# A change to a kernel

A Trainium2 kernel in raw Bass. Each change is traced through the code before it is run; then its result is given, and at the end why.

## The inputs

From the reference program:

~~~python
kernel_name = 'mk_gnn_resnorm_d4_gnn_r32_eda0b3'
~~~

The reference program's inputs, by name, type and shape:

~~~text
x: float32 [3125, 64]
src: int32 [100000]
dst: int32 [100000]
edge_attr_16: float32 [100000, 16]
edge_attr_64: float32 [100000, 64]
edge_attr_9: float32 [100000, 9]
edge_type_64: int32 [100000]
edge_weight1: float32 [100000, 1]
L0_gnn_W_l: float32 [64, 64]
L0_gnn_b_l: float32 [64]
L0_gnn_W_r: float32 [64, 64]
L0_gnn_b_r: float32 [64]
L0_gnn_W_e: float32 [16, 64]
L0_gnn_att: float32 [4, 16]
L0_gnn_bias: float32 [64]
L0_gnn_gamma: float32 [64]
L0_gnn_beta: float32 [64]
L1_gnn_Wq: float32 [64, 128]
L1_gnn_Cqk: float32 [64, 9, 128]
L1_gnn_Cv: float32 [64, 9, 128]
L1_gnn_k_w1: float32 [64, 64]
L1_gnn_k_b1: float32 [64]
L1_gnn_k_w2: float32 [64, 128]
L1_gnn_k_b2: float32 [128]
L1_gnn_v_w1: float32 [64, 64]
L1_gnn_v_b1: float32 [64]
L1_gnn_v_w2: float32 [64, 128]
L1_gnn_v_b2: float32 [128]
L1_gnn_W_out: float32 [128, 64]
L1_gnn_W_self: float32 [64, 64]
L1_gnn_gamma: float32 [64]
L1_gnn_beta: float32 [64]
L2_gnn_Wq: float32 [64, 64]
L2_gnn_bq: float32 [64]
L2_gnn_Wk: float32 [64, 64]
L2_gnn_bk: float32 [64]
L2_gnn_Wv: float32 [64, 64]
L2_gnn_bv: float32 [64]
L2_gnn_Wo: float32 [64, 64]
L2_gnn_bo: float32 [64]
L2_gnn_Wf: float32 [64, 64]
L2_gnn_bf: float32 [64]
L2_gnn_gamma: float32 [64]
L2_gnn_beta: float32 [64]
L3_gnn_basis: float32 [64, 64, 64]
L3_gnn_comp: float32 [64, 64]
L3_gnn_bias: float32 [64]
L3_gnn_res_w: float32 [64, 64]
L3_gnn_res_b: float32 [64]
L3_gnn_gamma: float32 [64]
L3_gnn_beta: float32 [64]
~~~

## The kernel

This version passes the check below. Parts that the changes do not touch are left out, as marked.

~~~python
import concourse.bass as bass
from concourse import mybir
from contextlib import ExitStack
F32 = mybir.dt.float32
I32 = mybir.dt.int32
BF16 = mybir.dt.bfloat16
F32R = mybir.dt.float32r
ALU = mybir.AluOpType
ACT = mybir.ActivationFunctionType
AX = mybir.AxisListType
NODES, EDGES, D = 3125, 100000, 64
P = 128
# ... lines 13 to 15 left out
C = 8
J = 784
NCH = J // C
EPAD = P * J
RELS = 64
SH = 9
CH = 16
# ... lines 23 to 27 left out
assert NP * K == NODES and NCH % 2 == 0 and EPAD >= EDGES
# ... lines 29 to 39 left out
def graph_kernel(nc, x, dst_shifted, src, ea16, ea64t, ea9, etype, ew, w64, we, cfix, w2, b1, b2, wout, vecs, basis,
# ... lines 41 to 60 left out
    with top:
# ... lines 62 to 80 left out
        SC = [sb(f"SC{b}", [P, 136, 1 + C]) for b in range(2)]
        MS = [sb(f"MS{b}", [P, 8, 1 + C]) for b in range(2)]
        parked = top.enter_context(nc.semaphore("parked"))
# ... lines 84 to 88 left out
        def phase_semaphore(name):
            sem = nc.alloc_semaphore(unique(name))
            open_semaphores.append(sem)
            return sem
# ... lines 93 to 96 left out
        def over_nodes(v, n=NP):
            return v[0:n, :].unsqueeze(1).to_broadcast([n, K, v.shape[1]])
        class Steps:
            def __init__(self, eng, sem, base=0):
                self.eng, self.sem, self.base, self.n = eng, sem, base, 0
            def do(self, ins):
                ins.then_inc(self.sem, 1)
                self.n += 1
                return ins
            def wait(self, back=0):
                self.eng.wait_ge(self.sem, self.base + (self.n - back))
            def then(self, ins):
                self.do(ins)
                self.wait()
        def chunks(eng, step, peeled=2):
            for t in range(peeled):
                step(t, t // 2, t % 2, t == 0, False)
            with eng.Fori(peeled // 2, NCH // 2 - 1) as n:
                step(n * 2, n, 0, False, False)
                step(n * 2 + 1, n, 1, False, False)
            step(NCH - 2, NCH // 2 - 1, 0, False, False)
            step(NCH - 1, NCH // 2 - 1, 1, False, True)
        def wait(eng, sem, value):
            if not isinstance(value, int) or value > 0:
                eng.wait_ge(sem, value)
                if eng is nc.sync and not isinstance(value, int):
                    eng.sem_inc(parked, 1)
# ... lines 124 to 133 left out
        with ExitStack() as ctx:
# ... lines 135 to 156 left out
            with nc.Block() as block:
                @block.sync
                def _(sp):
# ... lines 160 to 169 left out
                    sp.dma_start(VEC[:, :], vecs.to_broadcast([P, V_ALL])).then_inc(loaded, 16)
                    sp.dma_start(WO_T[:, :], wout).then_inc(loaded, 16)
                    sp.wait_ge(zeroed, 1)
                    def blank_spread(pieces):
                        for a in pieces:
                            sp.dma_start(spread.rearrange("(p a m) f -> p a (m f)", a=BLANKS, m=56)[:, a, :]
                                         .rearrange("p (r f) -> p r f", r=4),
                                         ZERO[:, :].unsqueeze(1).to_broadcast([P, 4, 14 * 64]))\
# ... lines 178 to 184 left out
                    for l in range(4):
                        sp.dma_start(carry_tabs[l].rearrange("(p k) f -> p k f", k=K),
                                     NULL[:, sum(ROW[:l]):sum(ROW[:l + 1])].unsqueeze(1)
                                     .to_broadcast([P, K, ROW[l]])).then_inc(carries_nulled, 16)
# ... lines 189 to 213 left out
                def _(v):
                    st = Steps(v, dve)
# ... lines 216 to 219 left out
                    nc.vector.tensor_tensor(FD[:, :, :], IDENT[:, :].unsqueeze(2).to_broadcast([P, P, 2]),
                                            FIRSTS[:, :].unsqueeze(1).to_broadcast([P, P, 2]), ALU.mult)\
                      .then_inc(diagonal, 1)
                    v.wait_ge(firsts_out, 1)
                    for half in range(2):
                        ks = slice(13 * half, 13 * half + 13)
                        below = CMP[:, 0:13 * SEGS].rearrange("p (k q) -> p k q", q=SEGS)
                        st.then(nc.vector.tensor_tensor(below,
                                                        FB[:, 0:SEGS].unsqueeze(1).to_broadcast([P, 13, SEGS]),
                                                        TH[:, ks].unsqueeze(2).to_broadcast([P, 13, SEGS]),
# ... lines 230 to 233 left out
                    st.do(nc.vector.tensor_tensor(SAME[:, :], DSTX[:, 0, :], DSTX[:, 1, :], ALU.is_equal))
                    st.do(nc.vector.tensor_tensor(ST[:, 5, 0:1], DSTX[:, 0, 0:1], DSTX[:, 0, J - 1:J],
                                                  ALU.is_equal))
                    st.wait()
                    st.do(nc.vector.tensor_scalar(BREAK[:, :], SAME[:, :], -1.0, -NEG, ALU.add, ALU.mult))
                    st.then(nc.vector.tensor_tensor(ST[:, 5, 0:1], ST[:, 5, 0:1], SAME[:, 0:1], ALU.mult))
                    st.do(nc.vector.tensor_scalar(PASS[:, :], ST[:, 5, 0:1], -1.0, -NEG, ALU.add, ALU.mult))
# ... lines 241 to 244 left out
                    for part, (k0, k1) in enumerate(PARTS):
                        v.wait_ge(seg_in[part], 16 * (k1 - k0))
                        below = CMP[:, 0:(k1 - k0) * SEG].rearrange("p (k q) -> p k q", q=SEG)
                        st.then(nc.vector.tensor_tensor(below, GS[:, k0:k1, :],
                                                        TH[:, k0:k1].unsqueeze(2).to_broadcast([P, k1 - k0, SEG]),
# ... lines 250 to 253 left out
                    st.do(nc.vector.tensor_tensor(HAS[:, :], ST[:, 2, 1:KT], ST[:, 2, 0:K], ALU.is_gt))
                    st.do(nc.vector.tensor_scalar(END_AT[:, :], ST[:, 2, 1:KT], -float(SEG + 2), 0.0, ALU.add,
                                                  ALU.max))
                    st.do(nc.vector.tensor_copy(FIRST_DST[:, :], DSTX[:, 0, 0:1]))
# ... lines 258 to 261 left out
                    st.do(nc.vector.tensor_scalar(START_AT[:, :], ST[:, 3, 0:K], float(EPAD), None, ALU.add))
# ... lines 263 to 279 left out
        def project(weights, n_out, biases, tables, keep, spread_at=None, spread_tab=spread, width=64):
            per = 512 // n_out
            units = [(k, min(per, K - k)) for k in range(0, K, per)]
            with ExitStack() as ctx:
# ... lines 284 to 292 left out
                with nc.Block() as block:
# ... lines 294 to 318 left out
                    def _(v):
                        for u, (k0, m) in enumerate(units):
                            v.wait_ge(m_done, u + 1)
                            nc.vector.tensor_tensor(
                                TAB[:, k0:k0 + m, :],
                                PO[u % 4][:, 0:m * n_out].rearrange("p (k n) -> p k n", k=m),
                                biases.unsqueeze(1).to_broadcast([P, m, n_out]), ALU.add).then_inc(m_copied, 1)
# ... lines 326 to 357 left out
        def project_relations():
            with ExitStack() as ctx:
# ... lines 360 to 380 left out
                with nc.Block() as block:
# ... lines 382 to 446 left out
                    def _(v):
# ... lines 448 to 457 left out
                        for r in range(4):
                            m = min(8 * r + 8, K) - 8 * r
                            v.wait_ge(res_done, r + 1)
                            nc.vector.tensor_tensor(
                                KEEP[:, 8 * r:8 * r + m, :], PT[r % 2][:, 0:m * 64].rearrange("p (k n) -> p k n", k=m),
                                vec("res_b").unsqueeze(1).to_broadcast([P, m, 64]), ALU.add).then_inc(res_copied, 1)
# ... lines 464 to 485 left out
        def before(n, b):
            return n - (1 - b)
        class Edges:
            def __init__(self, ctx, layer, tables, indices):
                self.layer, self.tables, self.indices = layer, tables, indices
                self.H, self.R = HEADS[layer], SUMS[layer]
                self.FE = self.H * CH
# ... lines 493 to 499 left out
                self.MSG = sb("MSG", [P, R, 1 + C], F32, ctx)
                self.DEC = self.pair("DEC", [P, R, 1 + C])
                self.OUT = self.pair("OUT", [P, C, R + H])
                self.EX = self.pair("EX", [P, 2, H, C])
# ... lines 504 to 506 left out
                self.T1 = sb("T1", [P, C, self.FE], F32, ctx)
                self.idx_in, self.attr_in, self.stored = (
                    [self.sem(f"{name}{b}") for b in range(2)] for name in ("idx_in", "attr_in", "stored"))
                self.rows_in = [[self.sem(f"rows{g}_in{b}") for b in range(2)] for g in range(len(tables))]
                self.ready, self.a_steps, self.b_steps = self.sem("ready"), self.sem("a_steps"), self.sem("b_steps")
                self.args_ready, self.exps_ready = self.sem("args_ready"), self.sem("exps_ready")
                self.decays_ready, self.scanned = self.sem("decays_ready"), self.sem("scanned")
                self.copied_out = self.sem("copied_out")
                if layer in (0, 2):
# ... lines 516 to 518 left out
                    self.HOLD = self.pair("HOLD", [P, 64, 1 + C]) if layer == 0 else self.DEC
                    self.FIRST = sb("FIRST", [P, 64], F32, ctx)
                    self.raw_in = [self.sem(f"raw_in{b}") for b in range(2)]
                    self.raw_turned, self.held, self.expanded = (self.sem("raw_turned"), self.sem("held"),
                                                                 self.sem("expanded"))
                    self.x_steps, self.first_in = self.sem("x_steps"), self.sem("first_in")
            def sem(self, name):
                return phase_semaphore(name)
# ... lines 527 to 530 left out
            def constants(self):
                fills = [(SC[1][:, :, :], 0.0), (MS[1][:, :, :], NEG), (self.BR[:, :, :], NEG)]
                fills += [(self.DEC[b][:, :, :], 0.0) for b in range(2)]
# ... lines 534 to 538 left out
                assert len(fills) == self.N_READY, len(fills)
# ... lines 540 to 547 left out
            def turn(self, act, t, n, b, first):
# ... lines 549 to 555 left out
                else:
                    act.sem_inc(parked, 1)
                    nc.scalar.activation(self.HOLD[b][:, :, 1:1 + C],
                                         SAME[:, bass.ds(t * C, C)].unsqueeze(1).to_broadcast([P, 64, C]),
                                         ACT.Copy).then_inc(self.held, 1)
            def expand(self, v, t, n, b, first):
                st = Steps(v, self.x_steps, t)
                if first:
                    wait(v, self.first_in, 16)
                    before_ = self.FIRST[:, :].unsqueeze(2)
                else:
                    before_ = self.XE[1 - b][:, :, C:C + 1]
                st.do(nc.vector.tensor_copy(self.XI[b][:, :, 0:1], before_))
                st.wait()
                wait(v, self.raw_turned, t + 1)
                if self.layer == 2:
                    wait(v, self.decays_ready, t + 1)
                else:
                    wait(v, self.held, t + 1)
                flat = lambda ap: ap.rearrange("p f j -> p (f j)")
                nc.vector.tensor_tensor_scan(flat(self.XE[b][:, :, :]), flat(self.HOLD[b][:, 0:64, :]),
                                             flat(self.XI[b][:, :, :]), 0.0, ALU.mult, ALU.add)\
                    .then_inc(self.expanded, 1)
                wait(v, self.expanded, t + 1)
            def gathers(self, pool):
                def step(t, n, b, first, last):
                    wait(pool, self.idx_in[b], (n + 1) * (16 * len(self.indices)))
                    if not first:
                        wait(pool, self.scanned, t - 1)
# ... lines 585 to 591 left out
                chunks(pool, step)
# ... lines 593 to 599 left out
            def maxima(self, v, st, t, n, b, first):
                nc_v, H = nc.vector, self.H
                st.do(nc_v.tensor_copy(self.LG[:, :, 0:1], MS[1 - b][:, 0:H, C:C + 1]))
                st.wait()
                if not first:
                    wait(v, self.copied_out, (t - 1) * 2)
                flat = lambda ap: ap.rearrange("p h j -> p (h j)")
                st.then(nc_v.tensor_tensor_scan(flat(MS[b][:, 0:H, :]), flat(self.BR[:, :, :]),
                                                flat(self.LG[:, :, :]), 0.0, ALU.add, ALU.max))
                if not first:
                    wait(v, self.exps_ready, t)
                st.do(nc_v.tensor_tensor(self.ARG[:, 0, :, :], MS[b][:, 0:H, 0:C], MS[b][:, 0:H, 1:1 + C],
# ... lines 612 to 616 left out
            def breaks(self, st, t):
                st.do(nc.vector.tensor_scalar(self.BR[:, :, 1:1 + C],
                                              BREAK[:, bass.ds(t * C, C)].unsqueeze(1)
                                              .to_broadcast([P, self.H, C]), 1.0, None, ALU.mult))
            def sums(self, v, t, n, b, first, rows, weight=None):
                H, FE, R = self.H, self.FE, self.R
                st = Steps(v, self.b_steps, t * (3 if self.weights else 2))
                wait(v, self.decays_ready, (t + 1) * self.n_decays())
                if self.layer == 2:
                    wait(v, self.exps_ready, t + 1)
                if weight is None:
                    w = self.EX[b][:, 1, :, :].unsqueeze(2).to_broadcast([P, H, CH, C])
                    st.do(nc.vector.tensor_tensor(
                        self.MSG[:, 0:FE, 1:1 + C].rearrange("p (h c) j -> p h c j", c=CH),
                        rows.rearrange("p j (h c) -> p h c j", c=CH), w, ALU.mult))
                    st.do(nc.vector.tensor_copy(self.MSG[:, FE:R, 1:1 + C], self.EX[b][:, 1, :, :]))
                else:
                    st.do(nc.vector.tensor_tensor(self.MSG[:, :, 1:1 + C], rows.rearrange("p j f -> p f j"),
                                                  weight.unsqueeze(1).to_broadcast([P, FE, C]), ALU.mult))
                st.do(nc.vector.tensor_copy(self.MSG[:, :, 0:1], SC[1 - b][:, 0:R, C:C + 1]))
                st.wait()
                if not first:
                    wait(v, self.copied_out, (t - 1) * self.n_copies())
                flat = lambda ap: ap.rearrange("p r j -> p (r j)")
                nc.vector.tensor_tensor_scan(flat(SC[b][:, 0:R, :]), flat(self.DEC[b][:, :, :]),
                                             flat(self.MSG[:, :, :]), 0.0, ALU.mult, ALU.add)\
                    .then_inc(self.scanned, 1)
                wait(v, self.scanned, t + 1)
# ... lines 645 to 648 left out
            def factors(self, act, t, n, b, first):
# ... lines 650 to 652 left out
                if not first:
                    wait(act, self.scanned, t - 1)
                if self.running_max:
                    nc.scalar.activation(self.EX[b][:, :, :, :], self.ARG[:, :, :, :], ACT.Exp)\
                      .then_inc(self.exps_ready, 1)
                    wait(act, self.exps_ready, t + 1)
                    decay = self.EX[b][:, 0, :, :]
                    nc.scalar.activation(self.DEC[b][:, 0:FE, 1:1 + C].rearrange("p (h c) j -> p h c j", c=CH),
                                         decay.unsqueeze(2).to_broadcast([P, H, CH, C]), ACT.Copy)\
                      .then_inc(self.decays_ready, 1)
                    nc.scalar.activation(self.DEC[b][:, FE:R, 1:1 + C], decay, ACT.Copy)\
                      .then_inc(self.decays_ready, 1)
                    return
                if self.layer == 2:
                    nc.scalar.activation(self.EX[b][:, 1, :, :], self.ARG[:, 1, :, :], ACT.Exp)\
                      .then_inc(self.exps_ready, 1)
                else:
                    self.same_factors(act, t, b, first)
            def same_factors(self, act, t, b, first):
                if not first:
                    wait(act, self.scanned, t - 1)
                act.sem_inc(parked, 1)
                nc.scalar.activation(self.DEC[b][:, :, 1:1 + C],
                                     SAME[:, bass.ds(t * C, C)].unsqueeze(1).to_broadcast([P, self.R, C]),
                                     ACT.Copy)\
                  .then_inc(self.decays_ready, 1)
            def store_rows(self, act, t, n, b, early):
                R, H = self.R, self.H
                wait(act, self.scanned, t + 1)
                if not early:
                    wait(act, self.stored[b], n * 16)
                nc.scalar.activation(self.OUT[b][:, :, 0:R], SC[b][:, 0:R, 1:1 + C].rearrange("p r j -> p j r"),
                                     ACT.Copy).then_inc(self.copied_out, 1)
                if self.running_max:
                    nc.scalar.activation(self.OUT[b][:, :, R:R + H],
                                         MS[b][:, 0:H, 1:1 + C].rearrange("p r j -> p j r"), ACT.Copy)\
                      .then_inc(self.copied_out, 1)
                wait(act, self.copied_out, (t + 1) * self.n_copies())
                act.dma_start(row_view(scan_tabs[self.layer], t), self.OUT[b][:, :, :])\
                   .then_inc(self.stored[b], 16)
            def drain_stores(self, act):
                for b in range(2):
                    wait(act, self.stored[b], NCH // 2 * 16)
        def edges_0(src_ap):
            with ExitStack() as ctx:
# ... lines 698 to 703 left out
                WKV = e.pair("WKV", [P, C, 256])
# ... lines 705 to 711 left out
                attr_t, attr_c, projected, we_in, cleared = (e.sem("attr_t"), e.sem("attr_c"), e.sem("projected"),
                                                             e.sem("we_in"), e.sem("cleared"))
                proj_used = e.sem("proj_used")
                w_in, w2_blank, b2_steps, b2_in = e.sem("w_in"), e.sem("w2_blank"), e.sem("b2_steps"), e.sem("b2_in")
                ZQ = sb("ZQ", [P, C, 128], F32, ctx)
                zq_ready, spread_q_zeroed = e.sem("zq_ready"), e.sem("spread_q_zeroed")
                eat_in, wkv_stored = ([e.sem(f"{name}{b}") for b in range(2)] for name in ("eat_in", "wkv_stored"))
                hidden, rectified, wkv_done, wkv_out = (e.sem("hidden"), e.sem("rectified"), e.sem("wkv_done"),
                                                        e.sem("wkv_out"))
                with nc.Block() as block:
                    @block.sync
                    def _(sp):
# ... lines 724 to 738 left out
                        def store_weights(t, n, b):
                            wait(sp, wkv_out, t * 4 + 4)
                            sp.dma_start(row_view(wkv_tab, t), WKV[b][:, :, :]).then_inc(wkv_stored[b], 16)
                        def step(t, n, b, first, last):
# ... lines 743 to 752 left out
                            if not isinstance(t, int) or t >= 2:
                                store_weights(t - 2, n - 1, b)
                        chunks(sp, step)
                        for b in range(2):
                            store_weights(NCH - 2 + b, NCH // 2 - 1, b)
                        for b in range(2):
                            wait(sp, wkv_stored[b], NCH // 2 * 16)
                        wait(sp, spread_q_zeroed, NCH * 16)
# ... lines 761 to 769 left out
                    def _(pe):
# ... lines 771 to 793 left out
                        def step(t, n, b, first, last):
# ... lines 795 to 810 left out
                        chunks(pe, step)
                    @block.scalar
                    def _(act):
# ... lines 814 to 828 left out
                        def take_weights(t, n, b, early):
                            if not early:
                                wait(act, wkv_stored[b], n * 16)
                            for cc in range(4):
                                wait(act, wkv_done, t * 4 + (cc + 1))
                                nc.scalar.activation(WKV[b][:, 2 * cc:2 * cc + 2, :].rearrange("p c n -> p (c n)"),
                                                     WK[cc][:, :], ACT.Copy).then_inc(wkv_out, 1)
                        def step(t, n, b, first, last):
                            early = isinstance(t, int) and t < 2
# ... lines 838 to 841 left out
                            if not last:
                                ahead(t + 1, n + b, 1 - b, False)
                                rectify(t + 1, 1 - b, isinstance(t, int) and t < 1)
                            e.store_rows(act, t, n, b, early)
                            take_weights(t, n, b, early)
                        chunks(act, step)
                        e.drain_stores(act)
                    @block.vector
                    def _(v):
# ... lines 851 to 853 left out
                        nc.vector.tensor_scalar(B2R[:, :, :], W2[:, :].unsqueeze(1).to_broadcast([P, 2, 256]), 0.0,
# ... lines 855 to 859 left out
                        def logits(t, n, b, first):
                            T, LG = e.T1, e.LG
                            st = Steps(v, e.a_steps, t * 9)
                            wait(v, e.rows_in[0][b], (n + 1) * (16 * C))
                            st.then(nc.vector.tensor_tensor(T[:, :, :], e.G[0][b][:, :, :],
                                                            e.XE[b][:, :, 1:1 + C].rearrange("p f j -> p j f"),
                                                            ALU.add))
                            wait(v, projected, t + 1)
                            nc.vector.tensor_tensor(T[:, :, :], T[:, :, :],
                                                    PROJ[:, :].rearrange("p (j f) -> p j f", j=C),
                                                    ALU.add).then_inc(proj_used, 1)
                            wait(v, proj_used, t + 1)
                            st.then(nc.vector.scalar_tensor_tensor(out=T[:, :, :], in0=T[:, :, :], scalar=0.2,
                                                                   in1=T[:, :, :], op0=ALU.mult, op1=ALU.max))
                            st.then(nc.vector.tensor_tensor(T[:, :, :], T[:, :, :],
                                                            vec("att").unsqueeze(1).to_broadcast([P, C, 64]),
                                                            ALU.mult))
                            if not first:
                                wait(v, e.args_ready, t)
                            e.breaks(st, t)
                            st.do(nc.vector.tensor_reduce(LG[:, :, 1:1 + C].rearrange("p h j -> p j h"),
                                                          T[:, :, :].rearrange("p j (h c) -> p j h c", c=CH),
                                                          AX.X, ALU.add))
                            e.maxima(v, st, t, n, b, first)
                            assert st.n == 9, st.n
                        def step(t, n, b, first, last):
                            e.expand(v, t, n, b, first)
                            logits(t, n, b, first)
                            e.sums(v, t, n, b, first, e.G[0][b][:, :, :])
                        chunks(v, step)
        def edges_2(src_ap):
            with ExitStack() as ctx:
                e = Edges(ctx, 2, [(kv_tab, 128, "src")], {"src": src_ap})
                with nc.Block() as block:
                    @block.sync
                    def _(sp):
                        def step(t, n, b, first, last):
                            e.load_indices(sp, t, n, b, first)
                            e.load_spread(sp, t, n, b, first)
                        chunks(sp, step)
# ... lines 900 to 905 left out
                    def _(act):
                        wait(act, e.ready, e.N_READY)
                        def step(t, n, b, first, last):
# ... lines 909 to 914 left out
                        chunks(act, step)
                        e.drain_stores(act)
                    @block.vector
                    def _(v):
                        wait(v, e.ready, e.N_READY)
                        def scores(t, n, b, first):
                            st = Steps(v, e.a_steps, t * 3)
                            wait(v, e.rows_in[0][b], (n + 1) * (16 * C))
                            st.then(nc.vector.tensor_tensor(e.T1[:, :, :], e.G[0][b][:, :, 0:64],
                                                            e.XE[b][:, :, 1:1 + C].rearrange("p f j -> p j f"),
                                                            ALU.mult))
                            st.then(nc.vector.tensor_reduce(e.LG[:, :, 0:C].rearrange("p h j -> p j h"),
                                                            e.T1[:, :, :].rearrange("p j (h c) -> p j h c", c=CH),
# ... lines 928 to 930 left out
                            if not first:
                                wait(v, e.exps_ready, t)
                            nc.vector.tensor_scalar(e.ARG[:, 1, :, :], e.LG[:, :, 0:C], 5.0, None, ALU.min)\
                              .then_inc(e.args_ready, 1)
                        def step(t, n, b, first, last):
                            e.expand(v, t, n, b, first)
                            scores(t, n, b, first)
                            e.sums(v, t, n, b, first, e.G[0][b][:, :, 64:128])
                        chunks(v, step)
        def edges_3():
            with ExitStack() as ctx:
                e = Edges(ctx, 3, [(rel_tab, 64, "rel")], {"rel": relidx})
                EW = sb("EW", [P, J], F32, ctx)
                ew_in = e.sem("ew_in")
                with nc.Block() as block:
                    @block.sync
                    def _(sp):
                        sp.dma_start(EW[:, :], ew).then_inc(ew_in, 16)
                        chunks(sp, lambda t, n, b, first, last: e.load_indices(sp, t, n, b, first))
# ... lines 950 to 954 left out
                    def _(act):
                        wait(act, e.ready, e.N_READY)
                        def step(t, n, b, first, last):
                            e.factors(act, t, n, b, first)
                            e.store_rows(act, t, n, b, first)
                        chunks(act, step)
                        e.drain_stores(act)
                    @block.vector
                    def _(v):
                        wait(v, e.ready, e.N_READY)
                        wait(v, ew_in, 16)
                        def step(t, n, b, first, last):
                            wait(v, e.rows_in[0][b], (n + 1) * (16 * C))
                            e.sums(v, t, n, b, first, e.G[0][b][:, :, :], EW[:, bass.ds(t * C, C)])
                        chunks(v, step)
        def edges_1(src_ap):
            with ExitStack() as ctx:
                e = Edges(ctx, 1, [(x1_tab, 64, "src")], {"src": src_ap})
                S9, WKV = e.pair("S9", [P, C, SH + 1]), e.pair("WKV", [P, C, 256])
                Q = e.pair("Q", [P, C, 128])
# ... lines 975 to 982 left out
                RW = e.pair("RW", [P, C, 256])
                CF = sb("CF", [P, 5, 256], F32, ctx)
                CHI, CLO = (sb(name, [P, 5 - WHOLE, 256], F32R, ctx) for name in ("CHI", "CLO"))
                RING = [e.bank(f"RING{i}") for i in range(4)]
                COLS = [e.bank(f"COLS{i}") for i in range(4)]
                xs_ready, staged, evacuated, split = (e.sem("xs_ready"), e.sem("staged"), e.sem("evacuated"),
                                                      e.sem("split"))
                col_done, col_used = e.sem("col_done"), e.sem("col_used")
                wkv_in, q_in = ([e.sem(f"{name}{b}") for b in range(2)] for name in ("wkv_in", "q_in"))
# ... lines 992 to 997 stand in the diff
                    @block.sync
                    def _(sp):
                        sp.dma_start(SRC[:, :], src_ap).then_inc(src_in, 16)
                        for ap, source in ((CF[:, 0:4, :], cfix[0:512, :].rearrange("(k p) n -> p k n", p=P)),
                                           (CF[0:64, 4, :], cfix[512:576, :]),
                                           (CF[64:128, 4, :], cfix[512:576, :])):
                            sp.dma_start(ap, source).then_inc(w_in, 16)
                        def step(t, n, b, first, last):
                            if not first:
                                wait(sp, xs_ready, (t - 1) * 2)
                            sp.dma_start(S9[b][:, :, :], row_view(ea9, t)).then_inc(e.attr_in[b], 16)
                            if not first:
                                wait(sp, col_used, t * 4 - 4)
# ... lines 1011 to 1016 stand in the diff
                    def _(pool):
                        e.constants()
                        pool.indirect_dma_start(out=FIRST_Q[:, :], out_offset=None, in_=q1_tab,
# ... lines 1020 to 1025 stand in the diff
                                wait(pool, q_expanded, t - 1)
                            nc.gpsimd.tensor_copy(HERE[b][:, :], SRC[:, bass.ds(t * C, C)]).then_inc(here, 1)
                            nc.gpsimd.tensor_copy(SAME_HERE[b][:, :], SAME[:, bass.ds(t * C, C)]).then_inc(here, 1)
                            wait(pool, here, t * 2 + 2)
                            if not first:
# ... lines 1031 to 1041 stand in the diff
                        def turn(t, b, h, k, first):
                            g = t * 2 + h
                            if k == 4:
                                holder_half, holder = g, 0
                            else:
                                holder_half, holder = g - 1, k + 1
                            if k == 4 or not (first and h == 0):
                                if holder < WHOLE:
                                    wait(pe, evacuated, holder_half * 5 + (holder + 1))
# ... lines 1051 to 1058 left out
                        def column(t, b, h, c, first):
# ... lines 1060 to 1062 left out
                            if c % 2 == 0 and not first:
                                wait(pe, col_used, t * 4 + (which - 3))
# ... lines 1065 to 1090 left out
                        def step(t, n, b, first, last):
                            if first:
                                half_step(0, 0, 0, True, lambda c: None)
                            else:
                                half_step(t, b, 0, False,
                                          lambda c: column(t - 1, 1 - b, 1, c, isinstance(t, int) and t == 1))
                            half_step(t, b, 1, first, lambda c: column(t, b, 0, c, first))
                        chunks(pe, step)
                        for c in range(4):
                            column(NCH - 1, 1, 1, c, False)
                    @block.scalar
                    def _(act):
                        wait(act, e.ready, e.N_READY)
                        def evacuate(t, b, h, first):
                            if not first:
                                wait(act, col_done, t * 4 - (2 if h == 0 else 0))
                            for k in range(5):
                                wait(act, staged, t * 10 + (5 * h + k + 1))
                                nc.scalar.activation(XF[h][:, k, :] if k < WHOLE else XHI[h][:, k - WHOLE, :],
# ... lines 1110 to 1118 stand in the diff
                        e.store_rows(act, NCH - 2, NCH // 2 - 1, 0, False)
                        e.factors(act, NCH - 1, NCH // 2 - 1, 1, False)
                        e.store_rows(act, NCH - 1, NCH // 2 - 1, 1, False)
                        e.drain_stores(act)
                    @block.vector
                    def _(v):
                        wait(v, e.ready, e.N_READY)
                        wait(v, w_in, 16 * 3)
# ... lines 1127 to 1130 left out
                        def outer(t, n, b, first, half):
# ... lines 1132 to 1137 left out
                            nc.vector.tensor_tensor(
                                XS[:, j, :, :],
                                e.G[0][b][:, j, :].unsqueeze(2).to_broadcast([P, 4, SH + 1, 64]),
                                S9[b][:, j, :].unsqueeze(3).to_broadcast([P, 4, SH + 1, 64]), ALU.mult)\
                              .then_inc(xs_ready, 1)
                        def lows(t, b, h, first):
                            if not first:
                                wait(v, col_done, t * 4 - (2 if h == 0 else 0))
                            for k in range(WHOLE, 5):
                                rows = slice(0, P) if k < 4 else slice(64, P)
                                hi = XHI[h][rows, k - WHOLE, :]
                                wait(v, evacuated, t * 10 + (5 * h + k + 1))
                                nc.vector.tensor_tensor(XLO[h][:, k - WHOLE, :] if k < 4 else hi,
                                                        RING[ring(h, k, b)][rows, :], hi.bitcast(F32),
# ... lines 1152 to 1158 stand in the diff
                                nc.vector.tensor_tensor(RW[b][:, two, :],
                                                        COLS[which][:, :].rearrange("p (c n) -> p c n", c=2),
                                                        WKV[b][:, two, :], ALU.mult).then_inc(col_used, 1)
                        def expand_q(t, n, b, first):
                            st = Steps(v, q_steps, t * (C - 1))
                            if first:
                                wait(v, first_q_in, 16)
                            wait(v, q_in[b], (n + 1) * 16)
                            wait(v, here, t * 2 + 2)
                            row = FIRST_Q[:, :] if first else Q[1 - b][:, C - 1, :]
                            for j in range(C):
                                ins = nc.vector.scalar_tensor_tensor(out=Q[b][:, j, :], in0=row,
                                                                     scalar=SAME_HERE[b][:, j:j + 1],
                                                                     in1=Q[b][:, j, :], op0=ALU.mult, op1=ALU.add)
                                row = Q[b][:, j, :]
                                if j < C - 1:
# ... lines 1175 to 1216 stand in the diff
            has_weights = R > FE
            groups = H // 4
            GR = 64 + 4 * has_weights
            with ExitStack() as ctx:
                def s(name):
                    return phase_semaphore(name)
                def bank(name):
                    return ctx.enter_context(nc.psum_tensor(unique(name), [P, 512], F32))
# ... lines 1225 to 1252 left out
                with nc.Block() as block:
# ... lines 1254 to 1335 left out
                    def _(v):
                        st = Steps(v, dve)
                        nv = nc.vector
                        tt = nv.tensor_tensor
                        for g in range(groups):
                            last = SC[1][:, :, C:C + 1].rearrange("p r j -> p (r j)")
                            st.do(nv.tensor_copy(LROW[:, 0, 0:64], last[:, 64 * g:64 * g + 64]))
                            if has_weights:
                                st.do(nv.tensor_copy(LROW[:, 0, 64:68], last[:, FE + 4 * g:FE + 4 * g + 4]))
                            if layer < 2:
                                m = MS[1][:, 4 * g:4 * g + 4, C:C + 1]
                                st.do(nv.tensor_copy(LROW[:, 1, 0:64].rearrange("p (h c) -> p h c", c=CH),
                                                     m.to_broadcast([P, 4, CH])))
                                st.do(nv.tensor_copy(LROW[:, 1, 64:68], m.rearrange("p h j -> p (h j)")))
                            else:
                                st.do(nv.memset(LROW[:, 1, :], 0.0))
                            st.do(nv.tensor_copy(LROW[:, 2, :], PASS[:, 0:1].to_broadcast([P, GR])))
# ... lines 1353 to 1359 left out
                            st.do(nv.memset(CW[0:GR, 1, 0:1], NEG))
                            st.do(tt(CW[0:GR, 1, 1:P], CW[0:GR, 0, 0:P - 1], CW[0:GR, 0, 1:P], ALU.subtract))
                            st.do(tt(CW[0:GR, 2, :], CT[0:GR, 1, :], CW[0:GR, 0, :], ALU.subtract))
# ... lines 1363 to 1365 left out
                            st.do(tt(CW[0:GR, 4, :], CT[0:GR, 0, :], CW[0:GR, 2, :], ALU.mult))
                            st.do(nv.memset(CS[0:GR, 0, 0:1], 0.0))
                            st.do(nv.memset(CS[0:GR, 1, 0:1], NEG))
                            st.do(nv.tensor_copy(CS[0:GR, 1, 1:1 + P], CW[0:GR, 0, :]))
# ... lines 1370 to 1373 left out
                            st.do(nv.tensor_copy(CROW[:, 64 * g:64 * g + 64], CB[:, 0:64]))
                            if has_weights:
                                st.do(nv.tensor_copy(CROW[:, FE + 4 * g:FE + 4 * g + 4], CB[:, 64:68]))
                            st.wait()
                            nv.tensor_copy(CROW[:, R + 4 * g:R + 4 * g + 4], CB[:, P:P + 64:CH])\
# ... lines 1379 to 1385 left out
                        for G in (GN, GC):
                            fac = G[N, :, R:WD]
                            st.do(tt(G[N, :, 0:FE].rearrange("p k (h c) -> p k h c", c=CH),
                                     G[N, :, 0:FE].rearrange("p k (h c) -> p k h c", c=CH),
                                     fac.unsqueeze(3).to_broadcast([NP, K, H, CH]), ALU.mult))
                            if has_weights:
                                st.do(tt(G[N, :, FE:R], G[N, :, FE:R], fac, ALU.mult))
                        st.wait()
                        st.then(tt(GN[N, :, 0:R], GN[N, :, 0:R], GC[N, :, 0:R], ALU.add))
                        st.then(tt(GN[N, :, 0:R], GN[N, :, 0:R],
                                   HAS[N, :].unsqueeze(2).to_broadcast([NP, K, R]), ALU.mult))
                        if has_weights:
# ... lines 1398 to 1400 left out
                            agg = GN[N, :, 0:FE].rearrange("p k (h c) -> p k h c", c=CH)
                            st.then(tt(agg, agg, MX[N, :, :].unsqueeze(3).to_broadcast([NP, K, H, CH]), ALU.mult))
# ... lines 1403 to 1418 left out
                        def layer_norm(x_ap, turn):
                            st.then(nv.tensor_reduce(SN[N, 0, :], x_ap, AX.X, ALU.add))
                            st.then(nv.tensor_scalar(SN[N, 1, :], SN[N, 0, :], 1.0 / 64, None, ALU.mult))
                            st.then(tt(SQ[N, :, :], x_ap, SN[N, 1, :].unsqueeze(2).to_broadcast([NP, K, 64]),
# ... lines 1423 to 1429 left out
                            return SN[N, 4, :].unsqueeze(2).to_broadcast([NP, K, 64])
# ... lines 1431 to 1490 left out
def kernel(**inputs):
# ... lines 1492 to 1502 left out
    arrays = {
# ... lines 1504 to 1507 left out
        "ea64t": padded(a["edge_attr_64"], EPAD).reshape(P, NCH, C // 2, 2, 64).transpose(1, 3, 4, 2, 0)
                 .reshape(NCH, P, 4 * P),
# ... lines 1510 to 1534 left out
~~~

## The check

Each version is built for the chip and then run in the instruction-level simulator with its race detector on. The run must end, and the outputs must be finite and agree with the reference within bounds. A version can fail by a data race, a semaphore race, a deadlock, NaN or inf, wrong values, a read of memory that it has not written, or a refusal by the build. The simulator fills memory that was never written with NaN and refuses most reads of bytes that still belong to an earlier tile.

## Change 1, to the kernel above

~~~diff
--- before.py
+++ after.py
@@ -992,6 +992,7 @@
                 first_q_in, q_steps, q_expanded = e.sem("first_q_in"), e.sem("q_steps"), e.sem("q_expanded")
                 w_in, rounded, c_split = e.sem("w_in"), e.sem("rounded"), e.sem("c_split")
                 src_in, here = e.sem("src_in"), e.sem("here")
+                asked, weighted = e.sem("asked"), e.sem("weighted")
                 def ring(h, k, b):
                     return (5 * h + k + 2 * b) % 4
                 with nc.Block() as block:
@@ -1011,6 +1012,7 @@
                             sp.dma_start(WKV[b][:, :, :], row_view(wkv_tab, t)).then_inc(wkv_in[b], 16)
                             if not first:
                                 wait(sp, q_expanded, t)
+                                wait(sp, asked, t - 1)
                             sp.dma_start(Q[b][:, :, :], row_view(spread_q, t)).then_inc(q_in[b], 16)
                         chunks(sp, step)
                     @block.gpsimd
@@ -1020,6 +1022,20 @@
                                                 in_offset=bass.IndirectOffsetOnAxis(ap=FIRST_DST[:, 0:1], axis=0))\
                             .then_inc(first_q_in, 16)
                         wait(pool, src_in, 16)
+                        def ask(t, n, b):
+                            wait(pool, wkv_in[b], (n + 1) * 16)
+                            wait(pool, q_expanded, t + 1)
+                            nc.gpsimd.tensor_tensor(WKV[b][:, :, 0:128], WKV[b][:, :, 0:128], Q[b][:, :, :], ALU.mult)\
+                              .then_inc(asked, 1)
+                        def messages(t, n, b):
+                            wait(pool, e.exps_ready, t + 1)
+                            wait(pool, col_used, t * 4 + 4)
+                            wait(pool, e.scanned, t)
+                            nc.gpsimd.tensor_tensor(
+                                e.MSG[:, 0:128, 1:1 + C].rearrange("p (h c) j -> p h c j", c=CH),
+                                RW[b][:, :, 128:256].rearrange("p j (h c) -> p h c j", c=CH),
+                                e.EX[b][:, 1, :, :].unsqueeze(2).to_broadcast([P, 8, CH, C]), ALU.mult)\
+                              .then_inc(weighted, 1)
                         def step(t, n, b, first, last):
                             if not first:
                                 wait(pool, e.rows_in[0][b], n * (16 * C))
@@ -1031,11 +1047,19 @@
                                 wait(pool, xs_ready, (t - 1) * 2)
                             pool.sem_inc(parked, 1)
                             for col in range(C):
+                                if col == 4 and (not isinstance(t, int) or t >= 4):
+                                    messages(t - 4, n - 2, b)
                                 pool.indirect_dma_start(
                                     out=e.G[0][b][:, col, :], out_offset=None, in_=x1_tab,
                                     in_offset=bass.IndirectOffsetOnAxis(ap=HERE[b][:, col:col + 1], axis=0),
                                 ).then_inc(e.rows_in[0][b], 16)
-                        chunks(pool, step)
+                            if not first:
+                                ask(t - 1, before(n, b), 1 - b)
+                        chunks(pool, step, 4)
+                        messages(NCH - 4, NCH // 2 - 2, 0)
+                        ask(NCH - 1, NCH // 2 - 1, 1)
+                        for t in range(NCH - 3, NCH):
+                            messages(t, t // 2, t % 2)
                     @block.tensor
                     def _(pe):
                         wait(pe, c_split, 1)
@@ -1110,9 +1134,9 @@
                                                      RING[ring(h, k, b)][:, :], ACT.Copy).then_inc(evacuated, 1)
                         def step(t, n, b, first, last):
                             evacuate(t, b, 0, first)
+                            evacuate(t, b, 1, first)
                             if not isinstance(t, int) or t >= 2:
                                 e.store_rows(act, t - 2, n - 1, b, isinstance(t, int) and t < 4)
-                            evacuate(t, b, 1, first)
                             if not first:
                                 e.factors(act, t - 1, before(n, b), 1 - b, isinstance(t, int) and t == 1)
                         chunks(act, step, 4)
@@ -1152,7 +1176,7 @@
                                                         ALU.subtract).then_inc(split, 1)
                         def products(t, n, b, half):
                             if half == 0:
-                                wait(v, wkv_in[b], (n + 1) * 16)
+                                wait(v, asked, t + 1)
                             for which in (2 * half, 2 * half + 1):
                                 two = slice(2 * which, 2 * which + 2)
                                 wait(v, col_done, t * 4 + (which + 1))
@@ -1175,42 +1199,55 @@
                                     st.then(ins)
                             ins.then_inc(q_expanded, 1)
                         def logits(t, n, b, first):
-                            st = Steps(v, e.a_steps, t * 7)
-                            wait(v, q_expanded, t + 1)
+                            st = Steps(v, e.a_steps, t * 6)
                             wait(v, col_used, (t + 1) * 4)
-                            st.then(nc.vector.tensor_tensor(e.T1[:, :, :], RW[b][:, :, 0:128], Q[b][:, :, :],
-                                                            ALU.mult))
                             if not first:
                                 wait(v, e.args_ready, t)
                             e.breaks(st, t)
                             st.do(nc.vector.tensor_reduce(e.LG[:, :, 1:1 + C].rearrange("p h j -> p j h"),
-                                                          e.T1[:, :, :].rearrange("p j (h c) -> p j h c", c=CH),
+                                                          RW[b][:, :, 0:128].rearrange("p j (h c) -> p j h c", c=CH),
                                                           AX.X, ALU.add))
                             e.maxima(v, st, t, n, b, first)
-                            assert st.n == 7, st.n
+                            assert st.n == 6, st.n
+                        def sums(t, n, b, first):
+                            st = Steps(v, e.b_steps, t * 2)
+                            wait(v, e.decays_ready, t * 2 + 2)
+                            wait(v, e.scanned, t)
+                            st.do(nc.vector.tensor_copy(e.MSG[:, 128:136, 1:1 + C], e.EX[b][:, 1, :, :]))
+                            st.do(nc.vector.tensor_copy(e.MSG[:, :, 0:1], SC[1 - b][:, :, C:C + 1]))
+                            wait(v, weighted, t + 1)
+                            st.wait()
+                            if not first:
+                                wait(v, e.copied_out, (t - 1) * 2)
+                            flat = lambda ap: ap.rearrange("p r j -> p (r j)")
+                            nc.vector.tensor_tensor_scan(flat(SC[b][:, :, :]), flat(e.DEC[b][:, :, :]),
+                                                         flat(e.MSG[:, :, :]), 0.0, ALU.mult, ALU.add)\
+                                .then_inc(e.scanned, 1)
+                            wait(v, e.scanned, t + 1)
                         def step(t, n, b, first, last):
                             if first:
                                 for half in range(2):
                                     outer(0, 0, 0, True, half)
-                            if not isinstance(t, int) or t >= 2:
-                                e.sums(v, t - 2, n - 1, b, False, RW[b][:, :, 128:256])
+                                expand_q(0, 0, 0, True)
                             if not last:
                                 outer(t + 1, n + b, 1 - b, False, 0)
                             lows(t, b, 0, first)
                             if not first:
                                 products(t - 1, before(n, b), 1 - b, 1)
-                                logits(t - 1, before(n, b), 1 - b, False)
-                            expand_q(t, n, b, first)
+                                logits(t - 1, before(n, b), 1 - b, isinstance(t, int) and t == 1)
+                            if not isinstance(t, int) or t >= 2:
+                                sums(t - 2, n - 1, b, isinstance(t, int) and t == 2)
                             if not last:
+                                expand_q(t + 1, n + b, 1 - b, False)
                                 outer(t + 1, n + b, 1 - b, False, 1)
                             lows(t, b, 1, first)
                             products(t, n, b, 0)
                         chunks(v, step, 4)
                         end = NCH - 1
-                        e.sums(v, end - 1, NCH // 2 - 1, 0, False, RW[0][:, :, 128:256])
+                        sums(end - 1, NCH // 2 - 1, 0, False)
                         products(end, NCH // 2 - 1, 1, 1)
                         logits(end, NCH // 2 - 1, 1, False)
-                        e.sums(v, end, NCH // 2 - 1, 1, False, RW[1][:, :, 128:256])
+                        sums(end, NCH // 2 - 1, 1, False)
         def finish_layer(layer):
             H, R, WD = HEADS[layer], SUMS[layer], ROW[layer]
             FE = H * CH
~~~

### Trace

1. Hunks in order.
 - Two semaphores, `asked` and `weighted`, are added.
 - SP waits `asked >= t - 1` before loading `Q[b]`.
 - Pool gains `ask` (in-place WKV[b][:, :, 0:128] times Q[b]) and `messages` (writes MSG rows 0:128, columns 1:9). Its loop now peels 4.
 - ACT runs `evacuate(t, b, 1)` before `store_rows(t - 2)`.
 - `products` waits `asked` instead of `wkv_in[b]`.
 - `logits` loses the T1 product and the `q_expanded` wait. Its base becomes `t * 6`, and it reduces RW directly.
 - A local `sums` replaces `e.sums`.
 - In the Vector step, `expand_q` runs one chunk ahead, and `sums(t-2)` follows `logits(t-1)`.

2. Arithmetic. Before, T1 = (COLS * WKV) * Q over columns 0:128. Now RW = COLS * (WKV * Q), the same product up to rounding. Columns 128:256 of WKV are untouched, so the messages are RW[128:256] * EX as before. Values stand.

3. Step counts. The old 7 was T1, breaks, reduce and four in `maxima`. Layer 0 confirms four: 9 minus three `then`, breaks, reduce. So 6 is right. The new `sums` has two `do` calls, base `t * 2`, and waits for 2t+2. `weighted` and `asked` rise once per chunk on Pool.

4. Does `ask(t)` see finished inputs? It waits `wkv_in[b] >= (n+1)*16` and `q_expanded >= t+1`. From step t+1 it is called as `ask(t - 1, before(n, b), 1 - b)` relative to that step. Step 1 gives before(0,1)=0 and waits 16. Step 2 gives before(1,0)=0, buffer 1, also 16. The tail uses NCH//2-1 and buffer 1. All match.

5. Who overwrites WKV[b] next? SP step t+2 waits `col_used >= 4t+4`, so all four products of chunk t are done. `products` first waited `asked >= t+1`, which follows Pool's own `wkv_in` wait. Bytes are safe, and no later DMA can fill an earlier `wkv_in` wait.

6. Who overwrites Q[b]? SP step t+2 waits `q_expanded >= t+2` and `asked >= t+1`. The first covers `expand_q(t+1)` reading Q[b][:, 7, :]; the second covers `ask(t)`. Closed by the added `wait(sp, asked, t - 1)`.

7. The removed `wait(v, q_expanded, t + 1)` in `logits` also separated the last instruction of `expand_q(t)` from `expand_q(t+1)`, which reads that row. The Trainium skill's VectorE page says DRAIN does not make a same-engine read after write safe, so some wait must remain. `expand_q(t+1)` waits `q_in[1-b]` for the load SP issues at step t+1, and SP issues it only after `q_expanded >= t+1`. For chunk 1 that is `q_expanded >= 1`. The order runs through SP, so it holds.

8. MSG. `messages(t)` waits `scanned >= t`, so scan t-1 has finished reading MSG. Vector also waits `scanned >= t` before writing rows 128:136 and column 0. Pool writes rows 0:128 in columns 1:9, so the concurrent writes share no byte. The scan follows both `weighted >= t+1` and `st.wait()`. Every element of [136, 9] has a writer: Pool, the EX copy, or the column-0 copy.

9. EX and RW as read by Pool. `messages(t)` waits `exps_ready >= t+1` and `col_used >= 4t+4`. EX[b] is next written by `factors(t+2)`, which waits `scanned >= t+1`; that scan waited `weighted >= t+1`. RW[b] is next written by `products(t+2, half 0)` at the end of Vector step t+2, after `sums(t)` in that step. `logits(t)` read RW in step t+1 and `maxima` waited all its steps. No hole.

10. Can step 0 and 1 start? Vector 0 needs rows 0, `q_in[0] >= 16` and `here >= 2`, all from SP 0 and Pool 0. `expand_q(1)` needs `q_in[1]`: SP step 1 needs `col_used >= 0`, `q_expanded >= 1`, `asked >= 0`, satisfied by `expand_q(0)`. It also needs `here >= 4` from Pool 1. `products(0, half 0)` needs `asked >= 1`: `ask(0)` at the end of Pool 1 wants `wkv_in[0] >= 16` and `q_expanded >= 1`. It runs.

11. Middle trip, t=10. `sums(8)` needs `weighted >= 9`, from `messages(8)` in Pool step 12. Pool 12 needs `q_expanded >= 11` (`expand_q(10)`, Vector 9) and `xs_ready >= 22` (outer of chunk 10, Vector 0..9). `messages(8)` needs `exps_ready >= 9` (ACT 9), `col_used >= 36` (Vector 9) and `scanned >= 8` (`sums(7)`, Vector 9). Earlier Pool work, `ask(10)` at the end of Pool 11, needs `q_expanded >= 11` and WKV chunk 10, whose SP load needs `col_used >= 36`. All are complete by Vector 9, so there is no cycle.

12. `expand_q(11)` in Vector 10 needs SP 11: `col_used >= 40` comes from `products(9, half 1)` earlier in the same Vector step, and `asked >= 10` is `ask(9)` in Pool 10. It also closes.

13. ACT reorder, t=10. `evacuate(10, h=1)` needs `col_done >= 40` and the staged turns of half 1. Those need outer(10) from Vector 9, plus `lows(10, 0)` for the interleaved columns. Vector reaches `lows(10, 0)` needing ACT's half-0 evacuation and rows 11. `logits(9)` needs `copied_out >= 16` and `exps_ready >= 9`, both from ACT 9. `store_rows(8)` needs `scanned >= 9`, from `sums(8)`, which does not wait on ACT's half-1 evacuation in step 10. The move frees ring banks earlier. The exact waits in the left-out half_step and outer lines are not shown.

14. Tail. Pool step NCH-1 issues `messages(NCH-5)`; afterwards NCH-4, the last `ask`, then NCH-3 to NCH-1. The last `ask` needs `q_expanded >= NCH`, done in Vector NCH-2. `messages(NCH-1)` needs `factors(NCH-1)`, which needs `logits(end)` and `scanned >= NCH-2`. Every chunk appears once.

15. Reordered Vector work. `maxima` for chunk t-1 waits `copied_out` for chunk t-3 before overwriting MS, and the scan for t-2 waits for t-4 before overwriting SC. Passing `first` as true for chunk 0 only drops waits of value 0 or less.

16. Legality. Pool operands are all fp32 in SBUF, with at most three free dimensions, the same shapes Vector used. GpSimd touches no PSUM. Cross-core staleness does not arise because each Pool operation stays on its own partitions. No tile grows. Two more semaphores are taken; the total cannot be formed from the printed lines.

17. The riskiest access is the next `expand_q` reading Q's last row after its direct wait went; SP's `wait(sp, q_expanded, t)` before the `q_in` load closes it. Next is the in-place WKV product, closed by `wait(v, asked, t + 1)`. No fault was found, so the forecast is a pass, with residual doubt over the hidden half_step and outer waits.

Verdict before the run: it passes the check (chance of passing: 83 in 100).

### Result

The version passed the check. It also gave the right result on a Trainium2 chip.

## Why change 1 passed

A near version deadlocked:

~~~text
DeadlockException: Deadlock detected!
simulate(): machine quiescent with 43 timeline(s) still parked — deadlock:
  core 0 I-2703: parked on SemWait { wait: SyncWait { sync_type: semaphore, id: 131, ant_name: Some("q_expanded"), wait_mode: sem_ge_imm, wait_value: Some(98), wait_reg: None }, receive_overhead_ns: 35 }
  core 0 I-3449: parked on SemWait { wait: SyncWait { sync_type: semaphore, id: 122, ant_name: Some("split"), wait_mode: sem_ge_imm, wait_value: Some(388), wait_reg: None }, receive_overhead_ns: 29 }
~~~

From that version to this one:

~~~diff
--- before.py
+++ after.py
@@ -1057,6 +1057,7 @@
                                 ask(t - 1, before(n, b), 1 - b)
                         chunks(pool, step, 4)
+                        messages(NCH - 4, NCH // 2 - 2, 0)
                         ask(NCH - 1, NCH // 2 - 1, 1)
-                        for t in range(NCH - 4, NCH):
+                        for t in range(NCH - 3, NCH):
                             messages(t, t // 2, t % 2)
                     @block.tensor
~~~

The dangerous place is Pool's tail, with NCH = 98. The passing version issues `messages(NCH - 4, NCH // 2 - 2, 0)`, chunk 94, before `ask(NCH - 1, NCH // 2 - 1, 1)`, whose wait is `q_expanded >= 98`.

The 98th increment comes from `expand_q(97)`, called in Vector step 96. In that step `sums(94)` stands ahead of it and waits `weighted >= 95`, which only `messages(94)` supplies. Pool's loop ends with `messages(93)` in step 97.

The near version put `ask(97)` ahead of `messages(94)`. Pool then waits for Vector and Vector for Pool. I-2703, parked on `q_expanded` 98, matches that `ask`. Vector's own wait on `weighted` is not among the two entries printed. I-3449, on `split` 388, is likely a TensorE follower: `lows(96, b, 1)` also stands after `sums(94)`. That reading takes four `split` increments per chunk (4 × 97 = 388), and the value of WHOLE is not printed.

Of the other tail messages, `messages(97)` must follow the `ask`: it needs `col_used >= 392`, hence all products of chunk 97, and the first of these waits `asked >= 98`. `messages(95)` needs `col_used >= 384`, hence products of chunk 95 in Vector step 96, and `scanned >= 95`, which `sums(94)` supplies; neither of these waits needs the last `ask`.

The deciding rule comes from the code's waits and issue order; the message confirms it. The near version on a chip: not run.

The trace in hindsight. The forecast was right. Step 11 came closest: it paired `sums(8)` with `weighted >= 9` and `messages(8)` in Pool step 12, and found its inputs ready after Vector 9. Step 14 listed the tail in the right order and gave `q_expanded >= NCH` "done in Vector NCH-2", but did not place `expand_q(97)` behind `sums(94)`, so the need for `messages(94)` before the last `ask` went unsaid. Step 17 then named other accesses as the riskiest.

Step 13 rested partly on left-out `half_step` and `outer` waits, and step 16 left the semaphore total open. The pass and the correct chip result settle both doubts for this version.

To carry over. When work handed to another engine runs several chunks behind in a software pipeline, trace the peeled tail on both queues: for each wait, list what stands ahead of its producer, and check that none of it needs work the waiting queue issues later.
